# A change to a kernel

A Trainium2 kernel in Tile. Each change is traced through the code before it is run; then its result is given, and at the end why.

## The inputs

The reference program's inputs, by name, type and shape:

~~~text
x: float32 [4, 384, 32, 32]
L0_conv_x_proj_weight: float32 [4, 44, 384]
L0_conv_dt_projs_weight: float32 [4, 384, 12]
L0_conv_dt_projs_bias: float32 [4, 384]
L0_conv_A_logs: float32 [1536, 16]
L0_conv_Ds: float32 [1536]
L0_conv_ln_weight: float32 [384]
L0_conv_ln_bias: float32 [384]
L0_ffn_gate_w: float32 [384, 4]
L0_ffn_gate_b: float32 [4]
L0_ffn_w1: float32 [4, 384, 1536]
L0_ffn_b1: float32 [4, 1536]
L0_ffn_w2: float32 [4, 1536, 384]
L0_ffn_b2: float32 [4, 384]
L1_conv_w_qkv: float32 [512, 384]
L1_conv_w_out: float32 [384, 512]
L1_conv_b_out: float32 [384]
L1_ffn_c_fc_1: float32 [1536, 32]
L1_ffn_c_fc_2: float32 [1, 12]
L1_ffn_c_proj_1: float32 [32, 1536]
L1_ffn_c_proj_2: float32 [12, 1]
~~~

## The kernel

This version passes the check below. Parts that the changes do not touch are left out, as marked.

~~~python
from contextlib import ExitStack, nullcontext
import numpy as np
import concourse.bass as bass
import concourse.tile as tile
from concourse import mybir
from concourse.masks import make_identity
F32 = mybir.dt.float32
I32 = mybir.dt.int32
AF = mybir.ActivationFunctionType
ALU = mybir.AluOpType
AX = mybir.AxisListType
PSUM = bass.MemoryType.PSUM
DRAM = bass.MemoryType.DRAM
P = 128
B = 4
D = 384
DC = D // P
HW = 32
L = HW * HW
HF = 512
NH = L // HF
KG = 4
ORDER = (0, 1, 3, 2)
NS = 16
R = 12
XD = R + 2 * NS
NE = 4
TOP = 2
HID = 1536
FC = HID // P
SLOT = 256
NROW = (TOP * L // P + NE - 1) * P
NFULL = TOP * L // SLOT
NHALF = (NROW - NFULL * SLOT) // P
NSLOT = NFULL + NHALF
HEADS = 8
HD = 64
LIMIT = 1e30
INNER = HEADS * HD
MB = L // P
DB = 32
NB = D // DB
NJ = P // DB
NG = NS // NJ
KR = 32
KJ = D // KR
_COLS = [
# ... lines 48 to 55 left out
COL = {}
_at = 0
for _name, _n in _COLS:
    COL[_name] = (_at, _at + _n)
    _at += _n
NCOL = _at
NARROW = {"kw": 8, "hs": 1, "kb": 1, "k4": 5, "got": 1, "bb": 2}
WIDE = {"kw": 10, "hs": 2, "kb": 1, "k4": 4, "got": 2, "bb": 2}
EXACT = {"kw": 4, "hs": 2, "kb": 1, "k4": 4, "got": 2}
FORWARD = 20000
NARROW_BANKS = {"s": 1, "o": 1, "p": 1}
WIDE_BANKS = {"s": 2, "o": 2, "p": 2}
class Room:
    def __init__(self, tc, ctx, name, bufs):
        self.tc, self.name, self.bufs = tc, name, bufs
        self.sb = ctx.enter_context(tc.tile_pool(name=name, bufs=1, reuse_waits="tile"))
    def open_banks(self, ctx, banks):
        self.banks = banks
        self.ps = ctx.enter_context(
            self.tc.tile_pool(name=self.name + "_ps", bufs=1, space=PSUM, reuse_waits="tile")
        )
    def tile(self, shape, tag, name):
        return self.sb.tile(shape, F32, tag=tag, name=name, bufs=self.bufs.get(tag, 1))
    def bank(self, tag, name):
        return self.ps.tile([P, HF], F32, tag=tag, name=name, bufs=self.banks[tag])
    def two(self, name):
        return self.ps.tile([P, 2, HF], F32, tag="s", name=name, bufs=self.banks["s"])
def halves(i):
    return slice(i * HF, (i + 1) * HF)
class Body:
    def __init__(self, ctx, tc, a):
        self.tc, self.nc, self.a = tc, tc.nc, a
        nc = self.nc
        const = ctx.enter_context(tc.tile_pool(name="const", bufs=1))
        self.const = const
        nc.scalar.preload_act_table_set("natural_log_exp_and_others")
        self.cols = const.tile([P, NCOL], F32, tag="cols", name="cols")
        nc.scalar.dma_start(out=self.cols, in_=a["cols"])
        self.ident = const.tile([P, P], F32, tag="ident", name="ident")
        make_identity(nc, self.ident)
        self.ones = const.tile([P, P], F32, tag="ones", name="ones")
        nc.gpsimd.memset(self.ones, 1.0)
        self.eps5 = const.tile([P, 1], F32, tag="eps5", name="eps5")
        nc.gpsimd.memset(self.eps5, 1e-5)
        self.eps6 = const.tile([P, 1], F32, tag="eps6", name="eps6")
        nc.gpsimd.memset(self.eps6, 1e-6)
        self.minus1 = const.tile([P, 1], F32, tag="minus1", name="minus1")
        nc.gpsimd.memset(self.minus1, -1.0)
        self.c2sum = const.tile([P, 1], F32, tag="c2sum", name="c2sum")
        lo, hi = COL["c2"]
        nc.vector.tensor_reduce(self.c2sum, self.cols[:, lo:hi], AX.X, ALU.add)
    def exp_again(self, ins):
        with self.tc.issue_after(ins), self.tc.high_priority():
            self.nc.scalar.preload_act_table_set("natural_log_exp_and_others")
    def inverse_root(self, out, var, eps, scale=1.0):
        self.nc.scalar.activation(out, var, AF.Ln, bias=eps, scale=scale)
        self.nc.scalar.activation(out, out, AF.Exp, scale=-0.5)
    def col(self, name, i):
        at = COL[name][0] + i
        return self.cols[:, at : at + 1]
    def layernorm(self, src, dst, eps, psum, work, parts=range(NH)):
        nc = self.nc
        for i in parts:
            sl = halves(i)
            mean = psum.tile([P, HF], F32, tag="ps", name="ln_mean")
# ... lines 121 to 127 left out
            for c in range(DC):
                sq = work.tile([P, HF], F32, tag="k2", name="ln_sq", bufs=6)
# ... lines 130 to 132 left out
            var = psum.tile([P, HF], F32, tag="ps", name="ln_var")
# ... lines 134 to 139 left out
            std = work.tile([P, nm], F32, tag="ln_std", name="ln_std", bufs=2)
            self.inverse_root(std, var[:, :nm], eps, scale=1.0 / D)
            rows = psum.tile([P, HF], F32, tag="ps", name="ln_rows")
# ... lines 143 to 149 left out
    def scan_layer(self, x1, between):
        nc, tc, a = self.nc, self.tc, self.a
        with ExitStack() as ctx:
            wp = ctx.enter_context(tc.tile_pool(name="s_w", bufs=1))
            work = ctx.enter_context(tc.tile_pool(name="s_work", bufs=1))
            dram = ctx.enter_context(tc.tile_pool(name="s_dram", bufs=3, space=DRAM))
            dap = ctx.enter_context(tc.tile_pool(name="s_da", bufs=2, space=PSUM))
            psum = ctx.enter_context(tc.tile_pool(name="s_ps", bufs=2, space=PSUM))
            wx = wp.tile([P, DC, KG, XD], F32, tag="wx", name="wx")
            nc.scalar.dma_start(out=wx, in_=a["wx"].rearrange("(c p) k m -> p c k m", p=P))
            nega = wp.tile([P, KG * NB * NG], F32, tag="nega", name="nega")
# ... lines 161 to 163 left out
            dsum = wp.tile([P, DC], F32, tag="dsum", name="dsum")
# ... lines 165 to 168 left out
            sel = wp.tile([P, DB], F32, tag="sel", name="sel")
# ... lines 170 to 172 left out
            def start(b):
                x = work.tile([P, DC, L], F32, tag="u", name="u")
                src = a["x"][b].rearrange("(c p) l -> p c l", p=P)
                if b > 0:
                    nc.sync.dma_start(out=x, in_=src)
                    self.layernorm(x, x, self.eps6, psum, work)
                    return x
                for i in range(NH):
                    nc.sync.dma_start(out=x[:, :, halves(i)], in_=src[:, :, halves(i)])
                self.layernorm(x, x, self.eps6, psum, work, parts=[0])
                return x
            def finish(b, y, i):
                self.layernorm(y, y, self.eps5, psum, work, parts=[i])
                for c in range(DC):
                    ins = nc.scalar.activation(
                        y[:, c, halves(i)], y[:, c, halves(i)], AF.Gelu,
                        bias=self.col("lnb", c), scale=self.col("lnw", c),
                    ).ins
                    rows = slice(c * P, (c + 1) * P)
                    x = work.tile([P, HF], F32, tag="k2", name="x", bufs=6)
                    nc.sync.dma_start(out=x, in_=a["x"][b][rows, halves(i)])
                    nc.gpsimd.tensor_add(x, x, y[:, c, halves(i)])
                    nc.sync.dma_start(out=x1[b][rows, halves(i)], in_=x)
                self.exp_again(ins)
            units = [
                (b, k, i)
# ... lines 199 to 203 left out
            ahead = []
            self.place_behind = None
            for _ in self.project(units[0], us[0], wx, work, dram, psum, ahead):
                pass
            self.layernorm(us[0], us[0], self.eps6, psum, work, parts=range(1, NH))
            self.under_way = {}
            carry = None
            for n, unit in enumerate(units):
                b, k, i = unit
                fed, ahead = ahead, []
                project = iter(())
                if n + 1 < len(units):
                    nb = units[n + 1][0]
                    if nb not in us:
                        us[nb] = start(nb)
                    project = self.project(units[n + 1], us[nb], wx, work, dram, psum, ahead)
                    next(project)
                if n % NH == 0:
                    carry = wp.tile([P, NB * NG], F32, tag=f"carry{n // NH % 2}", name="carry")
                if k == 0 and i == 0:
                    y = work.tile([P, DC, L], F32, tag="y", name="y")
                for c in range(DC):
                    acc = psum.tile([P, HF], F32, tag="ps", name="acc")
                    for _ in self.chunk(
                        unit, n % NH == 0, c, fed, carry, nega, sel, acc, work, dap
                    ):
                        next(project, None)
                    if k % 2 == 0:
                        ys = y[:, c, halves(i)]
# ... lines 233 to 243 left out
                if k == ORDER[-1]:
                    self.under_way.setdefault(b, fed[2])
                    finish(b, y, i)
                    if n + 1 == len(units) or units[n + 1][0] != b:
                        between(b)
    def project(self, unit, u, wx, work, dram, psum, made):
# ... lines 250 to 252 left out
        w = slice(i * (HW // NH), (i + 1) * (HW // NH))
        def part(c):
            if by_cols:
                return u[:, c, :].rearrange("p (h w) -> p w h", h=HW)[:, w, :]
            return u[:, c, halves(i)]
        def split(ap):
            return ap.rearrange("p (w h) -> p w h", h=HW) if by_cols else ap
        def k2(name, shape=(P, HF)):
            return work.tile([*shape], F32, tag="k2", name=name, bufs=6)
        wdt = k2("wdt", (R, D))
        nc.sync.dma_start(out=wdt, in_=a["wdt"][:, k, :])
        ps = psum.tile([P, HF], F32, tag="ps", name="xd_ps")
        for c in range(DC):
            nc.tensor.matmul(
                split(ps[:XD, :]), wx[:, c, k, :], part(c), start=(c == 0), stop=(c == DC - 1)
            )
        xd = k2("xd", (XD, HF))
        nc.scalar.copy(xd, ps[:XD, :])
        rows = dram.tile([2 * NS, HF], F32, tag="rows", name="rows")
# ... lines 272 to 274 left out
        for g in range(NG):
            bc = work.tile([P, 2, HF], F32, tag="bcs", name="bcs", bufs=5)
# ... lines 277 to 281 left out
        dd = dram.tile([2, D, HF], F32, tag="dd", name="dd")
        made += [bcs, dd]
        yield
        def begin(c):
            ps = psum.tile([P, HF], F32, tag="ps", name="dt_ps")
# ... lines 287 to 305 left out
        def behind(engine):
            if self.place_behind is None:
                return nullcontext()
            return self.tc.issue_after(self.place_behind[engine])
        for c in range(DC):
            ps, mag, one_e, lnw = begin(c)
            yield
            if b > 0:
                with behind("pool"):
                    nc.gpsimd.tensor_sub(mag, one_e, mag)
                    nc.gpsimd.tensor_sub(lnw, lnw, mag)
            yield
            d, du = mag, one_e
            rows = slice(c * P, (c + 1) * P)
            with behind("dve"):
                if b > 0:
                    nc.vector.tensor_add(ps, ps, lnw)
                nc.vector.tensor_mul(split(du), split(ps), part(c))
            nc.scalar.copy(d, ps)
            nc.sync.dma_start(out=dd[0, rows, :], in_=d)
            ins = nc.sync.dma_start(out=dd[1, rows, :], in_=du).ins
        made.append(ins)
    def chunk(self, unit, first, c, fed, carry, nega, sel, acc, work, dap):
        nc = self.nc
# ... lines 330 to 332 left out
        for q in range(NJ // 2):
            pair = []
            at = c * P + q * 2 * DB
            for s in range(2):
                t = work.tile([P, 2, HF], F32, tag="dtr", name="dtr", bufs=7)
# ... lines 338 to 344 left out
        def run(ap):
            return ap[:, ::-1] if k >= 2 else ap
        last = 0 if k >= 2 else HF - 1
        for g in range(NG):
            bc = bcs[g]
            out = []
            for q in range(NJ // 2):
                bx = work.tile([P, 2, HF], F32, tag="bx", name="bx", bufs=6)
                pool = nc.gpsimd.tensor_mul(
                    bx, dtr[q][1], bc[:, 0].unsqueeze(1).to_broadcast([P, 2, HF])
                ).ins
                cg = bc[:, 1]
                at = ((c * 2 + q) * NG + g) * 2
                for j in range(2):
                    block = c * NJ + 2 * q + j
                    col = (k * NB + block) * NG + g
                    da = dap.tile([P, HF], F32, tag="da", name="da")
# ... lines 362 to 366 left out
                    nc.vector.tensor_tensor_scan(
                        run(h), run(da), run(bx[:, j, :]), 0.0 if first else hold,
                        ALU.mult, ALU.add,
                    )
                    if q == 1:
                        if first:
                            nc.vector.tensor_copy(hold, h[:, last : last + 1])
                        dve = nc.vector.tensor_mul(bx[:, j, :], h, cg).ins
                if q == 0:
                    if first:
                        for j in range(2):
                            nc.vector.tensor_copy(
                                carry[:, at + j : at + j + 1], bx[:, j, last : last + 1]
                            )
                    pool = nc.gpsimd.tensor_mul(
                        bx, bx, cg.unsqueeze(1).to_broadcast([P, 2, HF])
                    ).ins
                out.append(bx)
            for q in range(NJ // 2):
# ... lines 386 to 391 left out
            self.place_behind = {"pool": pool, "dve": dve}
            yield
    def open_tail(self, ctx):
        nc, tc, a = self.nc, self.tc, self.a
        self.dram = ctx.enter_context(tc.tile_pool(name="t_dram", bufs=1, space=DRAM))
        self.x2 = [
            self.dram.tile([L, D], F32, tag=f"x2_{b}", name=f"x2_{b}") for b in range(B)
        ]
        self.sums = self.const.tile(
            [P, B, HEADS // 2, MB * 2, NH], F32, tag="sums", name="sums"
        )
        return Room(tc, ctx, "t", NARROW)
    def tail_batch(self, b, x1, room):
        if b == 0:
            self.moe_consts(room)
            self.ffn = []
            for _ in self.route(b, x1, room):
                pass
        xc = self.first_layer(b, room)
        beside = self.route(b + 1, x1, room) if b + 2 < B else iter(())
        att = self.attention(xc, self.sums[:, b], room, beside)
        with self.tc.high_priority(offset=FORWARD):
            self.ffn = self.mix(b, att, room)
    def first_layer(self, b, room):
        self.experts(b, self.slots, room, self.ffn)
        with self.tc.high_priority(offset=FORWARD):
            xt, xn = self.combine(b, *self.place, room)
            return self.prologue(xt, xn, room)
    def overflow(self, room):
        nc = self.nc
        flag = self.const.tile([1, 1], I32, tag="flag", name="flag")
        top = room.tile([P, 1], "top", "top")
        nc.vector.tensor_reduce(
            top, self.sums.rearrange("p b t m i -> p (b t m i)"), AX.X, ALU.max
        )
        ps = room.bank("p", "top_ps")
        nc.tensor.matmul(ps[:1, :P], top, self.ident, start=True, stop=True)
        nc.vector.tensor_reduce(top[:1, :], ps[:1, :P], AX.X, ALU.max)
        nc.vector.tensor_scalar(flag, top[:1, :], LIMIT, None, op0=ALU.is_gt)
        return flag
    def tokens(self, b):
        return self.x2[b].rearrange("(m p) d -> p m d", p=P)
    def stats(self, xt, eps, room):
        nc = self.nc
        n = xt.shape[1]
        st = room.tile([P, n, 6], "st", "st")
        mv = room.tile([P, n, 2], "mv", "mv")
        rstd = room.tile([P, n], "rstd", "rstd")
        for m in range(n):
            nc.vector.bn_stats(st[:, m, :], xt[:, m, :])
            nc.vector.bn_aggr(mv[:, m, :], st[:, m, :])
        self.inverse_root(rstd, mv[:, :, 1], eps)
        return mv[:, :, 0], rstd
    def less_mean(self, mean, rstd, room, tag):
        less = room.tile([P, MB], tag, "less")
        ps = room.bank("p", "less_ps")[:, :MB]
        self.nc.scalar.copy(ps, rstd)
        self.nc.vector.scalar_tensor_tensor(less, mean, -1.0, ps, op0=ALU.mult, op1=ALU.mult)
        return less
    def moe_consts(self, room):
        nc, a, wp = self.nc, self.a, self.const
        wg = wp.tile([P, DC, NE], F32, tag="wg", name="wg")
        nc.sync.dma_start(out=wg, in_=a["wg"].rearrange("(c p) e -> p c e", p=P))
        ps = room.bank("p", "wg_ps")
# ... lines 456 to 462 left out
        bg = wp.tile([P, NE], F32, tag="bg", name="bg")
        nc.sync.dma_start(out=bg, in_=a["bg"].partition_broadcast(P))
        self.bg = bg
        def count(name, shape, pattern, base=0, channel=0):
            i = wp.tile([P, *shape], I32, tag=name, name=name + "_i")
            nc.gpsimd.iota(i, pattern=pattern, base=base, channel_multiplier=channel)
            f = i.bitcast(F32)
            nc.vector.tensor_copy(f, i)
            return f
        before = count("before", [P], [[1, P]], channel=-1)
        nc.vector.tensor_scalar(before, before, 0.0, None, op0=ALU.is_gt)
        self.before = before
        lower = count("lower", [NE, NE], [[1, NE], [-1, NE]])
        nc.vector.tensor_scalar(lower, lower, 0.0, None, op0=ALU.is_gt)
        self.lower = lower
        self.full = count("full", [L // P], [[P, L // P]])
        self.slot_at = count("slot_at", [NSLOT], [[1, NSLOT]])
        size = NROW
        self.zero = wp.tile([P, P], F32, tag="zero", name="zero")
        nc.gpsimd.memset(self.zero, 0.0)
        self.rows, self.made = [], []
        for b in range(B):
            self.rows.append(self.dram.tile([size, D], F32, tag=f"rows{b}", name=f"rows{b}"))
            self.made.append(self.dram.tile([size, D], F32, tag=f"made{b}", name=f"made{b}"))
    def clear(self, b):
        nc = self.nc
        self.zeroed = []
        for at in range(0, NROW, P):
            ins = nc.sync.dma_start(
                out=self.rows[b][at : at + P, :].rearrange("p (c d) -> p c d", c=DC),
                in_=self.zero.unsqueeze(1).to_broadcast([P, DC, P]),
            ).ins
            self.depend(ins, self.under_way[b])
            self.zeroed.append(ins)
    def depend(self, later, earlier):
        self.tc.add_manual_dep(
            later, earlier.name,
            mybir.DependencyInfo(mybir.DependencyClass.Sync, mybir.DependencyReason.DATA),
            reason="order",
        )
    def route(self, b, x1, room):
        self.clear(b)
        parts = self.spread(b, x1, room)
        while True:
            with self.tc.high_priority(offset=FORWARD):
                if next(parts, self) is self:
                    return
            yield
    def spread(self, b, x1, room):
        nc = self.nc
        src = x1[b].rearrange("(c p) l -> p c l", p=P)
        st = room.tile([P, MB, 6], "r_st", "st")
        mv = room.tile([P, MB, 2], "r_mv", "mv")
        rstd = room.tile([P, MB], "r_rstd", "rstd")
        sc = room.tile([P, MB, NE], "sc", "sc")
        for m in [*range(MB // 2, MB, 2), *range(0, MB // 2, 2)]:
            x = room.tile([P, DC, 2 * P], "k4", "x")
            nc.sync.dma_start(out=x, in_=src[:, :, m * P : (m + 2) * P])
            xt = room.tile([P, 2, D], "k4", "xt")
            both = room.two("tt_ps") if b == 0 else None
            for o in range(2):
                ps = room.bank("p", "tt_ps") if both is None else both[:, o, :]
                cols = slice(o * P, (o + 1) * P)
                for c in range(DC):
                    nc.tensor.transpose(ps[:, c * P : (c + 1) * P], x[:, c, cols], self.ident)
                for c in range(DC):
# ... lines 529 to 531 left out
                    )
                if both is None:
                    nc.scalar.copy(xt[:, o, :], ps[:, :D])
                    nc.vector.tensor_copy(sc[:, m + o, :], ps[:, D : D + NE])
            if both is not None:
                nc.scalar.copy(xt, both[:, :, :D])
                nc.vector.tensor_copy(sc[:, m : m + 2, :], both[:, :, D : D + NE])
# ... lines 539 to 541 left out
            nc.sync.dma_start(out=self.tokens(b)[:, m : m + 2, :], in_=xt)
            yield
        self.inverse_root(rstd, mv[:, :, 1], self.eps5)
        nc.vector.tensor_mul(sc, sc, rstd.unsqueeze(2).to_broadcast([P, MB, NE]))
        nc.vector.tensor_add(sc, sc, self.bg.unsqueeze(1).to_broadcast([P, MB, NE]))
        less = self.less_mean(mv[:, :, 0], rstd, room, "r_less")
        pos, gate, expert = self.places(sc, room)
        yield
        placed = []
        for m in range(MB):
            if m % 2 == 0:
                xt = room.tile([P, 2, D], "k4", "xt")
# ... lines 554 to 558 left out
            for k in range(TOP):
                put = nc.gpsimd.indirect_dma_start(
                    out=self.rows[b][:, :],
                    out_offset=bass.IndirectOffsetOnAxis(ap=pos[:, k, m : m + 1], axis=0),
                    in_=xt[:, m % 2, :], in_offset=None,
                ).ins
                for other in placed:
                    self.tc.declare_no_dep(put, other, reason="rows of different tokens")
                for other in self.zeroed:
                    self.depend(put, other)
                placed.append(put)
            yield
        self.place, self.slots = (pos, gate), (expert, placed)
    def places(self, sc, room):
# ... lines 573 to 576 left out
        def small(shape):
            lo = used_up[0]
            used_up[0] = lo + int(np.prod(shape[1:]))
            letters = "abcd"[: len(shape) - 1]
            return area[:, lo : used_up[0]].rearrange(
                f"p ({' '.join(letters)}) -> p {' '.join(letters)}",
                **dict(zip(letters, shape[1:])),
            )
        def over(v):
            return v.unsqueeze(2).to_broadcast([P, nt, NE])
# ... lines 587 to 595 left out
        mine = sc.unsqueeze(3).to_broadcast(shape)
        other = prob.unsqueeze(2).to_broadcast(shape)
        above = room.tile(shape, "g_above", "g_above")
        same = small(shape)
        nc.vector.tensor_tensor(above, other, mine, op=ALU.is_gt)
        nc.vector.tensor_tensor(same, other, mine, op=ALU.is_equal)
        nc.vector.tensor_mul(same, same, self.lower.unsqueeze(1).to_broadcast(shape))
        nc.vector.tensor_add(above, above, same)
        rank = room.tile([P, nt, NE], "g_rank", "g_rank")
# ... lines 605 to 607 left out
        for k in range(TOP):
            nc.vector.tensor_scalar(chosen[:, k], number, float(k), None, op0=ALU.is_equal)
        nc.vector.tensor_scalar(rank, number, float(TOP), None, op0=ALU.is_lt)
        nc.vector.tensor_mul(prob, prob, rank)
        nc.vector.tensor_reduce(red, prob, AX.X, ALU.add)
        nc.vector.tensor_scalar_add(red, red, 1e-9)
        part = room.tile([P, nt], "g_red", "g_red")
        nc.vector.reciprocal(part, red)
        nc.vector.tensor_mul(sc, prob, over(part))
        n = nt * NE
        ps = small([P, 2 * n])
# ... lines 619 to 623 left out
        run = room.tile([P, nt, NE], "g_run", "g_run")
# ... lines 625 to 630 left out
        need = room.tile([P, NE, ns], "g_need", "g_need")
# ... lines 632 to 636 left out
        blocks = room.tile([P, NE], "g_blocks", "g_blocks")
# ... lines 638 to 642 left out
        first = room.tile([P, 2, NE + 1], "g_first", "g_first")
        nc.vector.memset(first[:, :, :1], 0.0)
        for e in range(NE):
            nc.vector.tensor_add(first[:, :, e + 1], first[:, :, e], used[:, :, e])
        pairs, odd = first[:, 0], first[:, 1]
        more = room.tile([P, 1], "g_more", "g_more")
        nc.vector.tensor_scalar(more, pairs[:, NE:], float(NFULL), None, op0=ALU.is_gt)
        at = cnt[:, 0]
        nc.vector.tensor_add(at, at, run[:, :nt, :])
        full, back = room.tile([P, NE], "g_full", "g_full"), small([P, NE])
# ... lines 653 to 665 left out
        )
        nc.vector.tensor_scalar(full, used[:, 0], float(SLOT), None, op0=ALU.mult)
        ends = room.tile([P, nt, NE], "g_ends", "g_ends")
        nc.vector.tensor_tensor(
# ... lines 670 to 676 left out
        row = room.tile([P, nt, NE], "g_row", "g_row")
        nc.vector.tensor_add(row, at, ends)
        pick = room.tile([P, 2, TOP, nt, NE], "g_pick", "g_pick")
# ... lines 680 to 687 left out
        pos = room.sb.tile([P, TOP, nt], I32, tag="g_pos", name="g_pos", bufs=2)
        nc.vector.tensor_copy(pos, picked[:, 0])
        def later(n, before, name):
            flags = room.tile([P, n, NE - 1], "g_" + name, "g_" + name)
            nc.vector.tensor_tensor(
                flags, self.slot_at[:, :n].unsqueeze(2).to_broadcast([P, n, NE - 1]),
                before[:, 1:NE].unsqueeze(1).to_broadcast([P, n, NE - 1]), op=ALU.is_ge,
            )
            return flags
        ef = room.tile([P, NSLOT], "g_ef", "g_ef")
# ... lines 698 to 700 left out
        half = room.tile([P, 2, NHALF], "g_half", "g_half")
# ... lines 702 to 709 left out
        expert = room.sb.tile([P, NSLOT], I32, tag="g_expert", name="g_expert", bufs=2)
        nc.vector.tensor_copy(expert, ef)
        weight = room.tile([P, TOP, nt], "g_weight", "g_weight")
        nc.vector.tensor_copy(weight, picked[:, 1])
        return pos, weight, expert
    def experts(self, b, routed, room, beside):
# ... lines 716 to 720 left out
        def fetch(s):
# ... lines 722 to 725 left out
            bb = room.tile([P, FC + D], "bb", "bb")
            nc.sync.dma_start(out=bb, in_=a["bb"][one].rearrange("e p x -> (e p) x"))
            w1, w2 = [], []
            for q in range(nw):
                w = room.tile([P, DC, wf * P], "kw", "w1")
# ... lines 731 to 736 left out
            for q in range(nw):
                w = room.tile([P, wf, D], "kw", "w2")
# ... lines 739 to 745 left out
        def extent(s):
            full = min(s, NFULL)
            return full * SLOT + (s - full) * P, SLOT if s < NFULL else P
        def gather(s):
            at, size = extent(s)
            xs = room.tile([P, size // P, D], "k4", "xs")
            got = nc.sync.dma_start(
                out=xs, in_=rows[at : at + size, :].rearrange("(t p) d -> p t d", p=P)
            ).ins
            for put in placed:
                self.depend(got, put)
            xc = room.tile([P, DC, size], "k4", "xc")
            ps = room.two("xc_ps").rearrange("p o (r l) -> p (o r) l", l=size)
            for c in range(DC):
                for t in range(size // P):
                    nc.tensor.transpose(
                        ps[:, c, t * P : (t + 1) * P], xs[:, t, c * P : (c + 1) * P], self.ident
                    )
            nc.vector.tensor_copy(xc, ps[:, :DC, :])
            return xc
        weights, xc = fetch(0), gather(0)
        beside = iter(beside)
        for s in range(NSLOT):
            w1, w2, bb = weights
            piece = next(beside, iter(()))
            at, size = extent(s)
            hs = room.tile([P, FC, size], "hs", "hs")
            f, two = 0, True
            while f < FC:
# ... lines 775 to 780 left out
                for r in range(n):
                    for c in range(DC):
                        nc.tensor.matmul(
                            ps[:, r, :], w1[(f + r) // wf][:, c, (f + r) % wf * P : ((f + r) % wf + 1) * P],
                            xc[:, c, :], start=(c == 0), stop=(c == DC - 1),
                        )
                for r in range(n):
# ... lines 788 to 790 left out
                f += n
            inner = next(piece, [])
            ins = nc.scalar.activation(hs, hs, AF.Gelu).ins
            for part in inner:
                with self.tc.issue_after(ins), self.tc.high_priority():
                    ins = nc.scalar.activation(part, part, AF.Gelu).ins
            self.exp_again(ins)
            if s + 1 < NSLOT:
                weights, xc = fetch(s + 1), gather(s + 1)
            y = room.tile([P, size // P, D], "k4", "y")
            for t in range(size // P):
# ... lines 802 to 807 left out
                nc.vector.tensor_add(y[:, t, :], out[:, :D], bb[:, FC:])
            next(piece, None)
            queue = nc.sync if s + 1 < NSLOT else nc.scalar
            queue.dma_start(
                out=made[at : at + size, :].rearrange("(t p) d -> p t d", p=P), in_=y
            )
    def combine(self, b, pos, gate, room):
        nc = self.nc
        xt = room.tile([P, MB, D], "kb", "xt")
        nc.sync.dma_start(out=xt, in_=self.tokens(b))
        diag = []
        for k in range(TOP):
            d = room.tile([P, MB, P], "k4", "diag")
# ... lines 821 to 826 left out
        for m in range(MB):
            got.append(room.tile([P, TOP, D], "kw", "got"))
            for k in range(TOP):
                nc.gpsimd.indirect_dma_start(
                    out=got[m][:, k, :], out_offset=None, in_=self.made[b][:, :],
                    in_offset=bass.IndirectOffsetOnAxis(ap=pos[:, k, m : m + 1], axis=0),
                )
# ... lines 834 to 842 left out
        nc.sync.dma_start(out=self.tokens(b), in_=xt)
        return xt, [got[m][:, 0, :] for m in range(MB)]
    def prologue(self, xt, xn, room):
        nc = self.nc
        mean, rstd = self.stats(xt, self.eps6, room)
        less = self.less_mean(mean, rstd, room, "less")
        for m in range(MB):
            nc.scalar.activation(
                xn[m], xt[:, m, :], AF.Identity, bias=less[:, m : m + 1], scale=rstd[:, m : m + 1]
            )
        xc = room.tile([P, DC, L], "hs", "xc")
        for c in range(DC):
            ps = room.two("tc_ps")
            for m in range(MB):
                nc.tensor.transpose(
                    ps[:, m // 4, m % 4 * P : (m % 4 + 1) * P], xn[m][:, c * P : (c + 1) * P],
                    self.ident,
                )
            nc.scalar.copy(xc[:, c, :], ps.rearrange("p o l -> p (o l)"))
        return xc
    def attention(self, xc, sums, room, beside=()):
        nc, a = self.nc, self.a
        def project(t):
            wq = room.tile([P, DC, P], "got", "wqkv")
            nc.sync.dma_start(
                out=wq, in_=a["wqkv"][:, t * P : (t + 1) * P].rearrange("(c p) e -> p c e", p=P)
            )
            w = room.tile([P, L], "kw", "w")
            for i in range(NH):
                ps = room.bank("p", "w_ps")
                for c in range(DC):
                    nc.tensor.matmul(
                        ps, wq[:, c, :], xc[:, c, halves(i)], start=(c == 0), stop=(c == DC - 1)
                    )
                nc.scalar.copy(w[:, halves(i)], ps)
            vt = room.tile([P, MB, P], "kw", "vt")
            for i in range(NH):
                ps = room.bank("p", "v_ps")
                for j in range(HF // P):
                    m = i * (HF // P) + j
                    nc.tensor.transpose(
                        ps[:, j * P : (j + 1) * P], w[:, m * P : (m + 1) * P], self.ident
                    )
                nc.scalar.copy(
                    vt[:, i * (HF // P) : (i + 1) * (HF // P), :].rearrange("p m e -> p (m e)"), ps
                )
            return w, vt
        def scores(t, w, i, j):
            ex = room.tile([P, 2, HF], "k4", "ex")
# ... lines 892 to 898 left out
            for o in range(2):
                ins = nc.scalar.activation(
                    ex[:, o, :], ps[:, o, :], AF.Exp, scale=HD**-0.5,
                    accum_out=sums[:, t, 2 * j + o, i : i + 1],
                ).ins
            return ex, ins
        def divide(t, att):
            inv = room.tile([P, 2 * MB], "inv", "inv")
            nc.vector.tensor_reduce(inv, sums[:, t], AX.X, ALU.add)
            nc.vector.reciprocal(inv, inv)
            ps = room.bank("p", "inv_ps")
            nc.tensor.matmul(ps[: 2 * MB, :P], inv, self.ident, start=True, stop=True)
            rows = room.tile([2 * MB, P], "inv_rows", "inv_rows")
            nc.vector.tensor_copy(rows, ps[: 2 * MB, :P])
            for i in range(NH):
                ps = room.bank("p", "bc_ps")
                for j in range(HF // P):
                    m = i * (HF // P) + j
                    for o in range(2):
                        at = 2 * m + o
                        nc.tensor.matmul(
                            ps[o * HD : (o + 1) * HD, j * P : (j + 1) * P],
                            self.ident[: 2 * MB, at : at + 1].to_broadcast([2 * MB, HD]),
                            rows, start=True, stop=True,
                        )
                nc.vector.tensor_mul(att[:, halves(i)], att[:, halves(i)], ps)
        steps = [(t, i, j) for t in range(HEADS // 2) for i in range(NH) for j in range(MB)]
        made = [project(0)]
        ahead = scores(0, made[0][0], 0, 0)
        atts = []
        beside = iter(beside)
        for n, (t, i, j) in enumerate(steps):
            if 2 * n >= len(steps) and n % 2 == 0:
                next(beside, None)
            ex, last = ahead
            if i == 0 and j == 0:
                atts.append(room.tile([P, L], "kw", "att"))
                if t + 1 < HEADS // 2:
                    made.append(project(t + 1))
            if n + 1 < len(steps):
                t2, i2, j2 = steps[n + 1]
                ahead = scores(t2, made[t2][0], i2, j2)
            if j == 0:
                out = room.bank("o", "o_acc")
            for o in range(2):
                cols = slice(o * HD, (o + 1) * HD)
                ins = nc.tensor.matmul(
                    out[cols, :], made[t][1][:, j, cols], ex[:, o, :],
                    start=(j == 0), stop=(j == MB - 1),
                ).ins
                if o == 0:
                    self.depend(ins, last)
            if j == MB - 1:
                nc.scalar.copy(atts[t][:, halves(i)], out)
                if i == NH - 1:
                    divide(t, atts[t])
        for _ in beside:
            pass
        return atts
    def open_last(self, b, room):
        nc, a = self.nc, self.a
        nt = INNER // P
        wa = room.tile([P, nt - 1, D], "kw", "wa")
        nc.sync.dma_start(out=wa, in_=a["wa"].rearrange("p (t d) -> p t d", d=D))
        wb = room.tile([P, 3, D], "kw", "wb")
        nc.sync.dma_start(out=wb, in_=a["wb"].rearrange("p (t d) -> p t d", d=D))
        xt = room.tile([P, MB, D], "kb", "xt")
        nc.sync.dma_start(out=xt, in_=self.tokens(b))
        nc.gpsimd.tensor_add(xt, xt, wb[:, 2, :].unsqueeze(1).to_broadcast([P, MB, D]))
        return wa, wb, xt
    def inner_weights(self, wc):
        nc = self.nc
        nc.sync.dma_start(out=wc, in_=self.a["wc"].rearrange("p (t d) -> p t d", d=D))
        fc1 = wc[:, 0, :].rearrange("p (q m) -> p q m", m=P)
        pj1 = wc[:, 1, :].rearrange("p (f r) -> p f r", r=KR)
        pj2 = wc[:, 2, :]
        lo, hi = COL["pj2"]
        nc.vector.tensor_mul(
            pj2.rearrange("p (r j) -> p r j", j=KJ), pj2.rearrange("p (r j) -> p r j", j=KJ),
            self.cols[:, lo:hi].unsqueeze(1).to_broadcast([P, KR, KJ]),
        )
        return fc1, pj1, pj2
    def outward(self, att, wa, wb, xt, ms, room):
        nc = self.nc
        nq, nt, n = P // KR, INNER // P, len(ms)
        zt = room.tile([P, n, KR], "zt", "zt")
        for at in range(0, n, 2):
            ps = room.two("o_ps")
            for o in range(2):
                m = ms[at + o]
                for t in range(nt):
                    w = wa[:, t, :] if t < nt - 1 else wb[:, 0, :]
                    nc.tensor.matmul(
                        ps[:, o, :D], att[t][:, m * P : (m + 1) * P], w,
                        start=(t == 0), stop=(t == nt - 1),
                    )
# ... lines 995 to 1005 left out
        shift = room.tile([P, n], "shift", "shift")
        nc.vector.tensor_scalar(shift, mean, self.c2sum, None, op0=ALU.mult)
        nc.vector.tensor_sub(zt, zt, shift.unsqueeze(2).to_broadcast([P, n, KR]))
        z4 = room.tile([P, n, nq, KR], "k4", "z4")
# ... lines 1010 to 1014 left out
    def turn(self, z4, z, room):
        nc = self.nc
        n = z4.shape[1]
        ps = room.two("z_ps").rearrange("p o l -> p (o l)")
        for m in range(n):
            nc.tensor.transpose(
                ps[:, m * P : (m + 1) * P], z4[:, m].rearrange("p r k -> p (r k)"), self.ident
            )
        nc.vector.tensor_copy(z, ps[:, : n * P])
    def mix(self, b, att, room):
        nc, a = self.nc, self.a
        nq = P // KR
        wa, wb, xt = self.open_last(b, room)
        z4 = self.outward(att, wa, wb, xt, list(range(MB)), room)
        nc.sync.dma_start(out=self.tokens(b), in_=xt)
        rest = room.tile([P, MB * D], "kb", "rest")
        ends = np.cumsum([0, 3 * D, L, P, D, D])
        wc, z, fy, o, xm = (rest[:, lo:hi] for lo, hi in zip(ends, ends[1:]))
        fc1, pj1, pj2 = self.inner_weights(wc.rearrange("p (t d) -> p t d", d=D))
        self.turn(z4, z, room)
        def piece(m):
            cols = slice(m * P, (m + 1) * P)
            nc.sync.dma_start(out=xm, in_=self.tokens(b)[:, m, :])
            inner = []
            for banks in (room.two("h_ps"), [room.bank("p", "h_ps"), room.bank("o", "h_ps")]):
                hs = room.tile([P, 2, FC // nq, P], "k4", "hs")
                for r in range(2):
                    row = 2 * len(inner) + r
                    rows = slice(row * KR, (row + 1) * KR)
                    ps = banks[r] if type(banks) is list else banks[:, r, :]
                    for q in range(FC // nq):
                        nc.tensor.matmul(
                            ps[:, q * P : (q + 1) * P], fc1[rows, q, :], z[rows, cols],
                            start=True, stop=True,
                        )
                if type(banks) is list:
                    for r in range(2):
                        nc.scalar.copy(
                            hs[:, r].rearrange("p q l -> p (q l)"), banks[r][:, : FC // nq * P]
                        )
                else:
                    nc.scalar.copy(hs.rearrange("p r q l -> p r (q l)"), banks[:, :, : FC // nq * P])
                inner.append(hs)
            yield inner
            out = room.bank("p", "f_acc")[:, :P]
            for f in range(FC):
                nc.tensor.matmul(
                    out[f % nq * KR : (f % nq + 1) * KR, :], pj1[:, f, :],
                    inner[f % nq // 2][:, f % 2, f // nq, :], start=(f < nq), stop=(f >= FC - nq),
                )
            nc.vector.tensor_copy(fy, out)
            ps = room.bank("p", "fo_ps")[:, :D]
            for c in range(DC):
                at = slice(c * P, (c + 1) * P)
                nc.tensor.matmul(ps[:, at], pj2[:, at], fy, start=True, stop=False)
                nc.tensor.matmul(ps[:, at], xm[:, at], self.ident, start=False, stop=True)
            nc.scalar.copy(o, ps)
            nc.sync.dma_start(
                out=a["out"][b].rearrange("(c p) l -> p c l", p=P)[:, :, cols],
                in_=o.rearrange("p (c l) -> p c l", l=P),
            )
            yield
        return [piece(m) for m in range(MB)]
    def last_layers(self, b, att, room):
        nc, a = self.nc, self.a
        nq = P // KR
        wa, wb, xt = self.open_last(b, room)
        wc = room.tile([P, 3, D], "kw", "wc")
        fc1, pj1, pj2 = self.inner_weights(wc)
        for i in range(NH):
            ms = list(range(i * MB // NH, (i + 1) * MB // NH))
            z = room.tile([P, HF], "k4", "z")
            self.turn(self.outward(att, wa, wb, xt, ms, room), z, room)
            out = room.bank("o", "f_acc")
            for at in range(0, FC, nq):
                hs = room.tile([P, nq, HF], "hs", "hs")
                for o in range(0, nq, 2):
                    ps = room.two("h_ps")
                    for r in range(o, o + 2):
                        rows = slice(r * KR, (r + 1) * KR)
                        nc.tensor.matmul(
                            ps[:, r - o, :], fc1[rows, at // nq, :], z[rows, :], start=True, stop=True
                        )
                    nc.scalar.activation(hs[:, o : o + 2, :], ps, AF.Gelu)
                for r in range(nq):
                    nc.tensor.matmul(
                        out[r * KR : (r + 1) * KR, :], pj1[:, at + r, :], hs[:, r, :],
                        start=(at == 0), stop=(at + nq == FC),
                    )
            y = room.tile([P, HF], "k4", "fy")
            nc.vector.tensor_copy(y, out)
            for c in range(DC):
                ps = room.bank("p", "fo_ps")
                for j in range(HF // P):
                    cols = slice(j * P, (j + 1) * P)
                    nc.tensor.matmul(
                        ps[:, cols], pj2[:, c * P : (c + 1) * P], y[:, cols],
                        start=True, stop=False,
                    )
                    nc.tensor.matmul(
                        ps[:, cols], xt[:, ms[j], c * P : (c + 1) * P], self.ident,
                        start=False, stop=True,
                    )
                o = room.tile([P, HF], "k4", "out")
                nc.scalar.copy(o, ps)
                nc.sync.dma_start(out=a["out"][b][c * P : (c + 1) * P, halves(i)], in_=o)
    def second_layer_exact(self):
        nc, tc, a = self.nc, self.tc, self.a
        with ExitStack() as ctx:
            wp = ctx.enter_context(tc.tile_pool(name="e_w", bufs=1))
            work = ctx.enter_context(tc.tile_pool(name="e_work", bufs=2))
            self.wqkv = wp.tile([P, DC, INNER], F32, tag="wqkv", name="wqkv")
            nc.sync.dma_start(out=self.wqkv, in_=a["wqkv"].rearrange("(c p) e -> p c e", p=P))
            vt = wp.tile([P, MB, HEADS // 2, 2, P], F32, tag="vt", name="vt")
# ... lines 1129 to 1131 left out
            for b in range(B):
                xc = work.tile([P, DC, L], F32, tag="xc", name="xc", bufs=1)
                att = work.tile([P, HEADS // 2, L], F32, tag="att", name="att", bufs=1)
                with ExitStack() as part:
                    room = Room(tc, part, f"e{b}", EXACT)
                    room.open_banks(part, NARROW_BANKS)
                    xt = room.tile([P, MB, D], "kb", "xt")
                    nc.sync.dma_start(out=xt, in_=self.tokens(b))
                    xn = [xt[:, m, :] for m in range(MB)]
                    nc.vector.tensor_copy(xc, self.prologue(xt, xn, room))
                with ExitStack() as part:
                    psum = part.enter_context(tc.tile_pool(name=f"e{b}_a", bufs=2, space=PSUM))
                    self.attention_exact(xc, att, work, psum)
                with ExitStack() as part:
                    room = Room(tc, part, f"e{b}_", EXACT)
                    room.open_banks(part, NARROW_BANKS)
                    self.last_layers(b, [att[:, t, :] for t in range(HEADS // 2)], room)
    def attention_exact(self, xn, att, work, psum):
        nc, wqkv, vt = self.nc, self.wqkv, self.vt
        for m in range(MB):
            ps = psum.tile([P, HEADS // 2, 2, HD], F32, tag="p", name="v_ps")
# ... lines 1153 to 1159 left out
        def project(t):
            wk = [work.tile([HD + 1, L], F32, tag="wk", name="wk", bufs=3) for _ in range(2)]
            wq = [work.tile([HD + 1, L], F32, tag="wq", name="wq", bufs=3) for _ in range(2)]
            for o in range(2):
                nc.gpsimd.memset(wk[o][HD:, :], 1.0)
            for i in range(NH):
                ps = psum.tile([P, HF], F32, tag="p", name="w_ps")
                for c in range(DC):
                    nc.tensor.matmul(
                        ps, wqkv[:, c, t * P : (t + 1) * P], xn[:, c, halves(i)],
                        start=(c == 0), stop=(c == DC - 1),
                    )
                for o in range(2):
                    rows = ps[o * HD : (o + 1) * HD, :]
                    nc.vector.tensor_copy(wk[o][:HD, halves(i)], rows)
                    nc.scalar.mul(wq[o][:HD, halves(i)], rows, HD**-0.5)
            return list(zip(wk, wq))
        def maxima(wk, wq):
            neg = work.tile([P, MB], F32, tag="neg", name="neg")
            for j in range(MB):
                ps = psum.tile([P, L], F32, tag="s", name="max_ps")
# ... lines 1181 to 1186 left out
            for i in range(NH):
                ps = psum.tile([P, HF], F32, tag="p", name="row_ps")
# ... lines 1189 to 1195 left out
        def weigh(h, wk, wq):
            out = psum.tile([P, L], F32, tag="o", name="o_acc", bufs=1)
            def weights(j):
                ps = psum.tile([P, L], F32, tag="s", name="s_ps")
                for i in range(NH):
                    nc.tensor.matmul(
                        ps[:, halves(i)], wk[:, j * P : (j + 1) * P], wq[:, halves(i)],
                        start=True, stop=True,
                    )
                ex = work.tile([P, L], F32, tag="k4", name="ex", bufs=8)
                nc.scalar.activation(ex, ps, AF.Exp)
                return ex
# ... lines 1208 to 1217 left out
            own = slice(0, HD) if h % 2 == 0 else slice(HD, P)
            sums = slice(HD, P) if h % 2 == 0 else slice(0, HD)
            inv = work.tile([P, L], F32, tag="inv", name="inv", bufs=1)
            nc.vector.reciprocal(inv[own, :], out[sums, :])
            nc.vector.tensor_mul(att[own, h // 2, :], out[own, :], inv[own, :])
        pending = None
        for t in range(HEADS // 2):
            for o, (wk, wq) in enumerate(project(t)):
                maxima(wk, wq)
                if pending is not None:
                    weigh(*pending)
                pending = (2 * t + o, wk, wq)
        weigh(*pending)
def build(nc, a):
    with tile.TileContext(nc, schedule_with_timeline_sim=True) as tc, ExitStack() as ctx:
        body = Body(ctx, tc, a)
        dram = ctx.enter_context(tc.tile_pool(name="x1", bufs=1, space=DRAM))
        x1 = [dram.tile([D, L], F32, tag=f"x1_{b}", name=f"x1_{b}") for b in range(B)]
        with ExitStack() as tail:
            room = body.open_tail(tail)
            def between(b):
                if b > 0:
                    body.tail_batch(b - 1, x1, room)
            with ExitStack() as banks:
                room.open_banks(banks, NARROW_BANKS)
                body.scan_layer(x1, between)
                wide = Room(tc, tail, "w", WIDE)
                wide.open_banks(banks, NARROW_BANKS)
                for _ in body.route(B - 1, x1, wide):
                    pass
                xc = body.first_layer(B - 1, wide)
            with ExitStack() as banks:
                wide.open_banks(banks, WIDE_BANKS)
                att = body.attention(xc, body.sums[:, B - 1], wide)
                with tc.high_priority(offset=FORWARD):
                    body.last_layers(B - 1, att, wide)
                flag = body.overflow(wide)
        over = nc.values_load(flag[0:1, 0:1], min_val=0, max_val=1)
        with tc.If(over > 0):
            body.second_layer_exact()
def layouts(inputs):
    i = {k: np.asarray(v) for k, v in inputs.items()}
    def vec(v, lead):
        return np.moveaxis(v.reshape(*lead, P, -1), len(lead), 0).reshape(P, -1)
    packed = {
        "alog": np.ascontiguousarray(
            i["L0_conv_A_logs"].reshape(KG, NB, DB, NG, NJ).transpose(4, 2, 0, 1, 3)
        ).reshape(P, -1),
        "dtb": vec(i["L0_conv_dt_projs_bias"], (KG, DC)),
        "ds": vec(i["L0_conv_Ds"], (KG, DC)),
        "lnw": vec(i["L0_conv_ln_weight"], (DC,)),
        "lnb": vec(i["L0_conv_ln_bias"], (DC,)),
        "pj2": np.broadcast_to(i["L1_ffn_c_proj_2"].reshape(1, -1), (P, KJ)),
        "c2": np.broadcast_to(i["L1_ffn_c_fc_2"].reshape(1, -1), (P, KJ)),
# ... lines 1272 to 1276 left out
    arrays = {
# ... lines 1278 to 1285 left out
        "bb": np.concatenate(
            [
                i["L0_ffn_b1"].reshape(NE, FC, P).transpose(0, 2, 1),
                np.broadcast_to(i["L0_ffn_b2"][:, None, :], (NE, P, D)),
            ],
            axis=2,
# ... lines 1292 to 1294 left out
        "wb": np.concatenate(
            [
                wout[-1],
                np.broadcast_to(np.tile(i["L1_ffn_c_fc_2"].reshape(-1), KR), (P, D)),
# ... lines 1299 to 1302 left out
        "wc": np.concatenate(
            [
                fc1.reshape(KR, FC // nq, nq, P).transpose(2, 0, 1, 3).reshape(P, -1),
                i["L1_ffn_c_proj_1"].T.reshape(FC, P, KR).transpose(1, 0, 2).reshape(P, -1),
                np.tile(eye.T, (nq, 1)),
# ... lines 1308 to 1312 left out
def kernel(**inputs):
# ... lines 1314 to 1317 left out
    a = {
        k: nc.dram_tensor(f"in_{k}", v.shape, mybir.dt.from_np(v.dtype), kind="ExternalInput").ap()
        for k, v in arrays.items()
    }
    a["out"] = nc.dram_tensor("out_0", (B, D, L), F32, kind="ExternalOutput").ap()
# ... lines 1323 to 1326 left out
~~~

## The check

Each version is built for the chip and then run in the instruction-level simulator with its race detector on. The run must end, and the outputs must be finite and agree with the reference within bounds. A version can fail by a data race, a semaphore race, a deadlock, NaN or inf, wrong values, a read of memory that it has not written, or a refusal by the build. The simulator fills memory that was never written with NaN and refuses most reads of bytes that still belong to an earlier tile. Tile gives a tile its slot at its first write; tiles of one tag take their slots in the order in which the code first writes them, while other ready work may be reordered; a deadlock over slots is found when the kernel is built.

## Change 1, to the kernel above

~~~diff
--- before.py
+++ after.py
@@ -74,6 +74,8 @@
         self.ps = ctx.enter_context(
             self.tc.tile_pool(name=self.name + "_ps", bufs=1, space=PSUM, reuse_waits="tile")
         )
+    def take_banks(self, other):
+        self.banks, self.ps = other.banks, other.ps
     def tile(self, shape, tag, name):
         return self.sb.tile(shape, F32, tag=tag, name=name, bufs=self.bufs.get(tag, 1))
     def bank(self, tag, name):
@@ -409,7 +411,7 @@
                 pass
         xc = self.first_layer(b, room)
         beside = self.route(b + 1, x1, room) if b + 2 < B else iter(())
-        att = self.attention(xc, self.sums[:, b], room, beside)
+        att = self.attention(xc, self.sums[:, b], room, beside, first=32, every=2)
         with self.tc.high_priority(offset=FORWARD):
             self.ffn = self.mix(b, att, room)
     def first_layer(self, b, room):
@@ -860,7 +862,7 @@
                 )
             nc.scalar.copy(xc[:, c, :], ps.rearrange("p o l -> p (o l)"))
         return xc
-    def attention(self, xc, sums, room, beside=()):
+    def attention(self, xc, sums, room, beside=(), first=0, every=1):
         nc, a = self.nc, self.a
         def project(t):
             wq = room.tile([P, DC, P], "got", "wqkv")
@@ -928,7 +930,7 @@
         atts = []
         beside = iter(beside)
         for n, (t, i, j) in enumerate(steps):
-            if 2 * n >= len(steps) and n % 2 == 0:
+            if n >= first and (n - first) % every == 0:
                 next(beside, None)
             ex, last = ahead
             if i == 0 and j == 0:
@@ -1075,6 +1077,14 @@
             )
             yield
         return [piece(m) for m in range(MB)]
+    def alone(self, pieces):
+        for piece in pieces:
+            for part in next(piece):
+                ins = self.nc.scalar.activation(part, part, AF.Gelu).ins
+            self.exp_again(ins)
+            yield
+            next(piece, None)
+            yield
     def last_layers(self, b, att, room):
         nc, a = self.nc, self.a
         nq = P // KR
@@ -1245,10 +1255,14 @@
                 wide.open_banks(banks, NARROW_BANKS)
                 for _ in body.route(B - 1, x1, wide):
                     pass
+                pieces, body.ffn = body.ffn, []
                 xc = body.first_layer(B - 1, wide)
             with ExitStack() as banks:
                 wide.open_banks(banks, WIDE_BANKS)
-                att = body.attention(xc, body.sums[:, B - 1], wide)
+                room.take_banks(wide)
+                att = body.attention(
+                    xc, body.sums[:, B - 1], wide, body.alone(pieces), first=2, every=4
+                )
                 with tc.high_priority(offset=FORWARD):
                     body.last_layers(B - 1, att, wide)
                 flag = body.overflow(wide)
~~~

### Trace

1. The diff, hunk by hunk.
   - `Room.take_banks` copies `banks` and `ps` from another Room.
   - `tail_batch` passes `first=32, every=2` to `attention`.
   - The `attention` signature gains `first=0, every=1`.
   - The test for `next(beside, None)` becomes `n >= first and (n - first) % every == 0`.
   - New generator `alone`: per piece, Gelu in place on the `hs` tiles (tag `k4`, pool `t`), `exp_again`, a yield, the second half of the piece, a yield.
   - `build`: `pieces, body.ffn = body.ffn, []` before the last `first_layer`. Later `room.take_banks(wide)`, and `attention` runs with `body.alone(pieces), first=2, every=4`. The PSUM tags touched are `s`, `o` and `p` of the second `w_ps` pool.

2. Does the new schedule for batches 0 to 2 differ? `steps` has 4 × 2 × 8 = 64 entries. The old test `2 * n >= 64 and n % 2 == 0` gives n = 32, 34, ..., 62. The new one gives n >= 32 with (n - 32) even, the same sixteen values. Nothing changes there.

3. Which pieces are in `pieces`? `scan_layer` calls `between(3)` last, which runs `tail_batch(2)`, and that sets `self.ffn = self.mix(2, ...)`, a list of 8 generators. None has run a line of its body, because `piece` is a generator function. The preparation in `mix` (`wa`, `wb`, `z`, `fc1`, `pj1`, `pj2`) is already emitted with pool `t_ps`, which is open at that time. `first_layer(3, wide)` reads `self.ffn`, now `[]`. In `experts`, `next(beside, iter(()))` gives an empty iterator for each of the 11 slots, then `inner = next(piece, [])` is `[]` and `next(piece, None)` does nothing. No expert result depends on a piece.

4. Do the pieces use a closed PSUM pool? The first `banks` stack closes both `t_ps` and the first `w_ps`. A piece calls `room.two("h_ps")` and `room.bank(...)` on the object passed to `mix`, which is the `room` of `build`. These read `self.ps` and `self.banks` at call time. `take_banks` runs after `wide.open_banks(banks, WIDE_BANKS)` and before `attention`, so they resolve to the open pool with 2 buffers per tag. Shapes per tag are the same for both Rooms: `[P, 2, HF]` for `s`, `[P, HF]` for `o` and `p`. Banks: 2 × 2 + 2 + 2 = 8, exactly PSUM's eight, and no new pool is opened. No piece straddles the switch, since all start afterwards.

5. Is the SBUF that the pieces read still theirs? `rest` has tag `kb` in pool `t`, one buffer, and the pool is entered on `tail`, which stays open. After `mix(2)` nothing else takes a tile from `t`: route, experts, combine, prologue, attention and last layers of batch 3 all receive `wide`. So `z`, `wc`, `fy`, `o` and `xm` inside `rest` remain. The two `hs` tiles per piece use tag `k4` of `t` with 4 or more buffers (5), and only pieces write it. Pool sizes do not change; both pools already lived through this attention.

6. Does `alone` run every piece to its end? The trips are n = 2, 6, 10, ..., 62, sixteen calls.
   - n = 2: `next(piece)` runs the h matmuls and returns `inner`, two tiles. Gelu, `exp_again`, yield.
   - n = 6: `next(piece, None)` runs `f_acc`, `fo_ps` and the output DMA for m = 0, then yields.
   - n = 34: the ninth call, first half of piece 4.
   - n = 58: first half of piece 7. n = 62: its second half, with the output DMA for m = 7.
   - `for _ in beside: pass` then ends the generator.
   All 8 column blocks of `out[2]` are written.

7. Is the Gelu applied once, before its reader? `piece` yields `inner` after the copies from PSUM. `alone` writes `nc.scalar.activation(part, part, AF.Gelu)` once per tile, in place. The second half reads `inner[f % nq // 2]` afterwards in program order, so the dependence is tracked. `part` is a whole SBUF tile, legal for ScalarE as input and output. `experts` issued the same instruction.

8. Can Exp and Gelu mix with the wrong table? An Exp from `scores` may fall between the two Gelus of a piece. The Trainium skill's "ScalarE: Activation LUTs" says a function absent from the active set yields a wrong result without a fault, and that the compiler back end normally puts a load before each activation that needs one. The printed code never preloads a Gelu set, so Gelu relies everywhere on loads that the kernel does not place itself; `exp_again` only adds an early load of the Exp set after the last Gelu. An Exp between them costs extra loads, not values.

9. Can slots of `o` deadlock? `o_acc` of group 0 is first written at n = 0 and lives through n = 7. At n = 2 the piece takes the second `o` slot for `h_ps`. Its release needs only the ScalarE copy into `hs`, which needs no later attention tile. At n = 8 the next `o_acc` finds a slot from either. Each group of 8 steps holds one piece start (n = 2, 10, ..., 58), so one `h_ps` falls between accumulators. With one buffer the same order would still be a chain, not a cycle.

10. Slots of `s` and `p`? At n = 2 the scores for step 2 are already emitted and their tile is freed by the two Exps. Those write `ex`, in the separate `k4` of `w`. The piece's `s` tile is freed by its copy, and step 3's scores follow. For `p`, `h_ps` is copied out before `f_acc` needs `inner`; `f_acc` is copied to `fy` before `fo_ps` needs it. No `w_ps`, `v_ps`, `inv_ps` or `bc_ps` waits on a piece result. Part of `scores` is left out, so its exact tile is unseen; its evacuation by Exp is printed.

11. Does `high_priority(offset=FORWARD)` on `last_layers` invert anything? Its `s`, `o` and `p` tiles come after all piece tiles in code order, and first writes per tag keep that order. The pieces' inputs do not depend on `last_layers`, so it waits and they finish.

12. PSUM conflicts between row tiles? The h matmuls use K = 32 from rows `row * 32`, but each row goes to its own bank: two halves of `s`, then one `p` and one `o`. The Trainium skill's PSUM page warns about different row tiles in one bank; a new owner of a bank follows the evacuation of the previous one. The `o_acc` accumulation is in another bank than `h_ps`, so the `start=True` of one cannot clear the other's written bits.

13. DRAM: `xm` reads `tokens(2)`, written in `mix(2)`; of the `x2` buffers batch 3 writes `x2_3` only. `out[2]` and `out[3]` are disjoint. `second_layer_exact` comes after the whole tail in program order, so its possible writes of `out` are ordered behind the pieces.

14. Weighing: no fault was found. The riskiest new access is a piece's PSUM write after its original pool closed; `room.take_banks(wide)`, before the first `next`, closes it. Next is the shared `o` tag, closed by two buffers and a copy independent of attention. The forecast is a pass, with residual doubt about scheduling in unseen lines.

Verdict before the run: it passes the check (chance of passing: 89 in 100).

### Result

The version passed the check.

## Why change 1 passed

A near version was refused by the build:

~~~text
AssertionError: assertion failed: !self.released
  line 932, in attention: next(beside, None)
  line 1080, in alone: for part in next(piece):
  line 1039, in piece: for banks in (room.two("h_ps"), [room.bank("p", "h_ps"), room.bank("o", "h_ps")]):
  line 82, in two: return self.ps.tile([P, 2, HF], F32, tag="s", name=name, bufs=self.banks["s"])
~~~

From that version to this one:

~~~diff
--- before.py
+++ after.py
@@ -75,4 +75,6 @@
             self.tc.tile_pool(name=self.name + "_ps", bufs=1, space=PSUM, reuse_waits="tile")
         )
+    def take_banks(self, other):
+        self.banks, self.ps = other.banks, other.ps
     def tile(self, shape, tag, name):
         return self.sb.tile(shape, F32, tag=tag, name=name, bufs=self.bufs.get(tag, 1))
@@ -1258,4 +1260,5 @@
             with ExitStack() as banks:
                 wide.open_banks(banks, WIDE_BANKS)
+                room.take_banks(wide)
                 att = body.attention(
                     xc, body.sums[:, B - 1], wide, body.alone(pieces), first=2, every=4
~~~

The risk lies in generators that outlive their PSUM pool. `mix(2)` returns eight `piece` generators with no line of their bodies run. They hold `room`, whose pool `t_ps` was entered on the first `banks` stack. That stack has closed before `body.attention` first reaches `next(beside, None)` at n = 2.

`room.take_banks(wide)` comes after `wide.open_banks(banks, WIDE_BANKS)` and before that call. `two` and `bank` look up `self.ps` and `self.banks` when called, so every piece tile comes from the open pool. That pool holds 2 × 2 + 2 + 2 = 8 banks, all of PSUM. The SBUF pool of `room` was entered on `tail` and is still open, so `rest` and the `k4` tiles stay valid.

The near version lacks exactly this method and call. Its message, `assertion failed: !self.released`, arises in `two` under `piece` and `alone`: a tile was asked of a released pool. The rule, that a closed pool gives no tile, comes from the message.

The earlier batches were safe because `experts` ran their pieces while `t_ps` was open. In the new loop sixteen calls, n = 2 to 62 in steps of 4, finish 8 pieces of two halves. The pass shows build and simulation only; a run on a chip is not run.

The trace in hindsight. The forecast was right. Step 4 decided it: it asked whether pieces use a closed PSUM pool and closed that with lookup at call time and the place of `take_banks`. Step 6 recounts correctly: sixteen calls, ninth at n = 34, last at n = 62. Step 3's 11 slots are 8 full and 3 half. One sentence of step 10 is false as a statement about slots: `w_ps`, `v_ps`, `inv_ps` and `bc_ps` share tag `p` with `f_acc` and `fo_ps`, and tiles of one tag are first written in code order, so the `w_ps` emitted at n = 16 does wait for the first writes of earlier pieces' `f_acc` and `fo_ps`, which need the Gelu results. It is harmless because those pieces wait on no later attention tile. The result settles, for the builder and simulator, the doubts over slots in steps 9 to 11 and over unseen scheduling in step 14. Step 9's remark on one `o` buffer is not run. Step 10 rested partly on the left-out lines of `scores`. Step 8 leans on table loads that the kernel does not place itself, which the simulator does not settle for a chip.

To carry over. When generators that allocate tiles are run later than before, check that each pool they look up is still open at the first `next`, PSUM and SBUF pools separately, and that the number of calls drains every generator.
